# A change to a kernel

A Trainium2 kernel in raw Bass. Each change is traced through the code before it is run; then its result is given, and at the end why.

## The inputs

From the reference program:

~~~python
kernel_name = 'mk_xattn_ffn_d1_seqx_r8_f20e63'
_drawn_inputs = setup_inputs
def setup_inputs(seed: int=0):
    np.random.seed(seed)
    _w = jnp.asarray
    def _rec_inputs():
        import jax
        import jax.numpy as jnp
        _rk = jax.random.key(seed)
        x = -0.0002928 + 1 * jax.random.normal(jax.random.fold_in(_rk, 1), (16, 128, 256), jnp.float32)
        _lenS = 128 - jax.random.randint(jax.random.fold_in(_rk, 7), (16,), 0, max(1, 128 // 4) + 1, jnp.int32)
        _lenS2 = 128 - jax.random.randint(jax.random.fold_in(_rk, 8), (16,), 0, max(1, 128 // 4) + 1, jnp.int32)
        fside_S2_0 = -0.00337071 + 1.01897 * jax.random.normal(jax.random.fold_in(_rk, 11), (128,), jnp.float32)
        _ctx_2048P = jax.random.normal(jax.random.fold_in(_rk, 12), (16, 16, 256), jnp.float32)
        _ctx_2048c = jax.random.dirichlet(jax.random.fold_in(_rk, 512), 0.3 * jnp.ones((16,), jnp.float32), (16, 128))
        _ctx_2048t = jnp.einsum('bsk,bkd->bsd', _ctx_2048c, _ctx_2048P)
        _ctx_2048t = _ctx_2048t * jax.lax.rsqrt(jnp.mean(jnp.square(_ctx_2048t)) + 1e-12) * 0.953939
        ctx_2048 = 0.000675642 + 1.00031 * (_ctx_2048t + 0.3 * jax.random.normal(jax.random.fold_in(_rk, 612), (16, 128, 256), jnp.float32))
        return (x, fside_S2_0, ctx_2048)
    x, fside_S2_0, ctx_2048 = _rec_inputs()
    def _L0_xattn_setup():
        import jax, jax.numpy as jnp
        import numpy as np
        key = jax.random.key(seed)
        ks = jax.random.split(key, 5)
        B, D, L, NH = (2, 128, 256, 8)
        H = D // NH
        return {'v': jax.random.normal(ks[0], (B, D, L), jnp.float32), 'k': jax.random.normal(ks[1], (H, L), jnp.float32) * 0.1, 'bias': jax.random.normal(ks[2], (D,), jnp.float32), 'x1': jax.random.normal(ks[3], (B, D, L), jnp.float32), 'x2': jax.random.normal(ks[4], (B, D, L), jnp.float32), 'num_heads': NH}
    _L0_xattn_all = _L0_xattn_setup()
    _L0_xattn_in = {k: v for k, v in _L0_xattn_all.items() if k in ('k',)}
    del _L0_xattn_all
    def _L0_ffn_setup():
        import jax, jax.numpy as jnp
        import numpy as np
        E, TOPK, H, I = (8, 2, 256, 512)
        SOFTCAP = 30.0
        key = jax.random.key(seed)
        ks = jax.random.split(key, 5)
        s = 1.0 / np.sqrt(H)
        si = 1.0 / np.sqrt(I)
        return {'hidden_states': jax.random.normal(ks[0], (4, 256, H), jnp.float32), 'w_gate': jax.random.normal(ks[1], (H, E), jnp.float32) * s, 'w1': jax.random.normal(ks[2], (E, H, I), jnp.float32) * s, 'w3': jax.random.normal(ks[3], (E, H, I), jnp.float32) * s, 'w2': jax.random.normal(ks[4], (E, I, H), jnp.float32) * si}
    _L0_ffn_all = _L0_ffn_setup()
    _L0_ffn_in = {k: v for k, v in _L0_ffn_all.items() if k in ('w_gate', 'w1', 'w3', 'w2')}
    del _L0_ffn_all
    return {'x': x, 'fside_S2_0': fside_S2_0, 'ctx_2048': ctx_2048, 'L0_xattn_k': _L0_xattn_in['k'], 'L0_ffn_w_gate': _L0_ffn_in['w_gate'], 'L0_ffn_w1': _L0_ffn_in['w1'], 'L0_ffn_w3': _L0_ffn_in['w3'], 'L0_ffn_w2': _L0_ffn_in['w2']}
def setup_inputs(seed=0):
    import zlib
    import numpy as np
    out = dict(_drawn_inputs(seed))
    spreads = {}
    factors = {}
    for name, (base, spread) in spreads.items():
        noise = np.random.default_rng([zlib.crc32(name.encode()), seed]).standard_normal(out[name].shape)
        drawn = base * np.exp(spread * noise) if base else spread * noise
        out[name] = jnp.asarray(drawn.astype(out[name].dtype))
    for name, factor in factors.items():
        out[name] = (out[name] * factor).astype(out[name].dtype)
    return out
~~~

## The kernel

This version passes the check below. Parts that the changes do not touch are left out, as marked.

~~~python
from contextlib import ExitStack
import concourse.bass as bass
from concourse import mybir
P = 128
F32 = mybir.dt.float32
F32R = mybir.dt.float32r
I32 = mybir.dt.int32
ALU = mybir.AluOpType
ACT = mybir.ActivationFunctionType
AX = mybir.AxisListType
LN_EPS = 1e-5
SOFTCAP = 30.0
TOPK = 2
def xattn_ffn_kernel(nc, x, fside, ctx, k, w_gate, w1, w3, w2, out):
    B, D, L = x.shape
    H = k.shape[0]
    NH = D // H
    E = w_gate.shape[1]
    INNER = w1.shape[2]
    LB = L // P
    KB = INNER // P
    TOKENS = B * D
    CAP = TOKENS + P
    TILES = (TOPK * TOKENS + E * (P - 1)) // P
    SPARE = TILES - TOPK * TOKENS // P
    ROW = L + 2
    W_COL, ID_COL = L, L + 1
    CH = 512 // P
    NC = NH // CH
    assert B * NH == P and LB == 2 and NC == 2 and KB * P == 512 and H % 2 == 0
    kpad = nc.dram_tensor("kpad", (H, P + L), F32, kind="Internal").ap()
    regions = nc.dram_tensor("regions", (E * CAP + SPARE * P, ROW), F32, kind="Internal").ap()
    out_rows = out.rearrange("b d l -> (b d) l")
    def head_rows(t, h):
        return bass.AP(tensor=t.tensor, offset=h * (NH * L), ap=[[D * L, B], [L, NH], [1, L]])
    with ExitStack() as es:
        def sb(name, shape, dt=F32, scope=es):
            return scope.enter_context(nc.sbuf_tensor(name, shape, dt))
        def sem(name):
            return es.enter_context(nc.semaphore(name))
        def sems(name, n=2):
            return [sem(f"{name}{i}") for i in range(n)]
        ident = sb("ident", [P, P])
# ... lines 44 to 51 left out
        region = sb("region", [P, E])
# ... lines 53 to 67 left out
        flip = sb("flip", [P, P])
# ... lines 69 to 75 left out
        skip = sb("skip", [P, L])
        xn = sb("xn", [P, 2, L])
        st2 = sb("st2", [P, 2, 6])
        mv2 = sb("mv2", [P, 2, 2])
        ve2 = sb("ve2", [P, 2, 1])
# ... lines 81 to 86 left out
        tmax = sb("tmax", [P, 2])
        nbias = sb("nbias", [P, 2])
        ex = sb("ex", [P, 2, E])
        esum = sb("esum", [P, 2])
        rsum = sb("rsum", [P, 2])
        prob = sb("prob", [P, 2, E])
        best = sb("best", [P, 2, 8])
        best_at = sb("best_at", [P, 2, 8], mybir.dt.uint32)
# ... lines 95 to 99 left out
        pos = sb("pos", [P, 2, E])
        hpos = sb("hpos", [P, 2, TOPK, E])
        destf = sb("destf", [P, 2, TOPK])
        dest = sb("dest", [P, 4, TOPK], I32)
# ... lines 104 to 129 left out
            hank = sb("hank", [P, H, L], scope=mixing)
# ... lines 131 to 133 left out
            xr = sb("xr", [P, 4, L], scope=mixing)
            cr = sb("cr", [P, 4, L], scope=mixing)
            xhat = sb("xhat", [P, 2, L], scope=mixing)
            u = sb("u", [P, 2, L], scope=mixing)
            toep = sb("toep", [P, 2, L], scope=mixing)
            mixT = sb("mixT", [P, 2, LB, P], scope=mixing)
            base = sb("base", [P, 2, L], scope=mixing)
# ... lines 141 to 143 left out
        bank = [es.enter_context(nc.psum_tensor(f"bank{i}", [P, 512], F32)) for i in range(8)]
        conv_bank = [[bank[2 * m + c] for c in range(NC)] for m in range(LB)]
        vc_bank = bank[4]
        mix_bank = bank[5]
        skip_bank = bank[6]
# ... lines 149 to 163 left out
        s_diag = sem("s_diag")
        s_toepps = sem("s_toepps")
        s_toep = sem("s_toep")
        s_x, s_c = sems("s_x", 4), sems("s_c", 4)
        s_sum1, s_nm1, s_ssq1, s_ve1 = sem("s_sum1"), sem("s_nm1"), sem("s_ssq1"), sem("s_ve1")
        s_rstd1, s_nmr1, s_xhat = sem("s_rstd1"), sem("s_nmr1"), sem("s_xhat")
        s_st2 = sem("s_st2")
# ... lines 171 to 173 left out
        s_vcT = sem("s_vcT")
# ... lines 175 to 177 left out
        s_mixT = sem("s_mixT")
        s_mixps = sem("s_mixps")
        s_skps = sem("s_skps")
        s_skip, s_base = sem("s_skip"), sem("s_base")
        s_xn, s_mv2, s_rstd2, s_mv2a = sem("s_xn"), sem("s_mv2"), sem("s_rstd2"), sem("s_mv2a")
# ... lines 183 to 186 left out
        s_tmax, s_nb, s_ex = sem("s_tmax"), sem("s_nb"), sem("s_ex")
        s_rsum, s_prob = sem("s_rsum"), sem("s_prob")
        s_best, s_best_at, s_best_f = sem("s_best"), sem("s_best_at"), sem("s_best_f")
        s_hot, s_mask = sem("s_hot"), sem("s_mask")
        s_wt, s_msum_a, s_msum, s_rankps = sem("s_wt"), sem("s_msum_a"), sem("s_msum"), sem("s_rankps")
        s_pos, s_hpos, s_destf, s_dest = sem("s_pos"), sem("s_hpos"), sem("s_destf"), sem("s_dest")
# ... lines 193 to 209 left out
        TABLE_STEPS = 14
        def after(eng, s, n):
            if not (isinstance(n, int) and n <= 0):
                eng.wait_ge(s, n)
        def wait_apart(eng, *waits):
            for s, n in waits:
                eng.wait_ge(s, n)
            eng.sem_inc(s_apart[eng.engine], 1)
        def loads(eng, pair, n, q):
            after(eng, pair[q], (n - q) * 8 + 16)
        def scattered(eng, h, h4):
            if not (isinstance(h, int) and h < 0):
                eng.wait_ge(s_scat[h4], (h - h4) * 8 + 32)
        def steps(eng, step, lags, count, unroll=2):
            top = max(lags)
            lo = -(-max(top + 1, 2) // unroll) * unroll
            hi = lo + (count - lo) // unroll * unroll
            def live(t):
                return [0 <= t - g < count for g in lags]
            for t in range(lo):
                step(t, t % unroll, live(t))
            with eng.Fori(lo // unroll, hi // unroll) as i:
                for r in range(unroll):
                    step(i * unroll + r, r, [True] * len(lags))
            for t in range(hi, count + top):
                step(t, t % unroll, live(t))
        NORM, PREPARE, CONVOLVE, TO_ROWS, ROUTE, PLACE, SEND = range(7)
        def landed(eng, ring, h, h4):
            eng.wait_ge(ring[h4], (h - h4) * 4 + 16)
        def fill_behind(eng, part):
            eng.wait_ge(s_tab, 1)
            for e in range(part, E, 2):
                at = eng.value_load(fill_at[0:1, e:e + 1], min_val=e * CAP, max_val=e * CAP + TOKENS)
                eng.dma_start(regions[bass.ds(at, P), :], filler[:, :]).then_inc(s_fill[part], 16)
        CHUNKS = 2 * E
        def high_chunks(act, chunks):
            for n in chunks:
                act.activation(W13h[:, n // 2, n % 2], W13[:, n // 2, n % 2], ACT.Copy).then_inc(s_high, 1)
        def low_chunks(eng, chunks):
            for n in chunks:
                eng.wait_ge(s_high, n + 1)
                eng.tensor_tensor(W13l[:, n // 2, n % 2], W13[:, n // 2, n % 2], W13h[:, n // 2, n % 2].bitcast(F32),
                                  ALU.subtract).then_inc(s_low, 1)
        block = es.enter_context(nc.Block())
        @block.sync
        def _(sp):
            def load_x(h, q):
                after(sp, s_base, h - 3)
                after(sp, s_vcps, h - 3)
                sp.dma_start(xr[:, q, :], head_rows(x, h)).then_inc(s_x[q], 16)
                sp.dma_start(cr[:, q, :], head_rows(ctx, h)).then_inc(s_c[q], 16)
# ... lines 261 to 269 left out
            for n in range(4):
                sp.dma_start(hank[:, n * (H // 4):(n + 1) * (H // 4), :], bass.AP(
                    tensor=kpad.tensor, offset=n * (H // 4) * (P + L) + 1,
                    ap=[[1, P], [P + L, H // 4], [1, L]])).then_inc(s_diag, 16)
                if n == 0:
                    sp.wait_ge(s_diag, 16)
            def load_weights(e, part):
                if part == 0:
                    sp.dma_start(W13[:, bass.ds(e, 1), 0].rearrange("p e c n -> p (e c) n"), bass.AP(
                        tensor=w1.tensor, offset=e * (L * INNER),
                        ap=[[INNER, P], [P * INNER, LB], [1, INNER]])).then_inc(s_w, 16)
                else:
                    sp.dma_start(W13[:, bass.ds(e, 1), 1].rearrange("p e c n -> p (e c) n"), bass.AP(
                        tensor=w3.tensor, offset=e * (L * INNER),
                        ap=[[INNER, P], [P * INNER, LB], [1, INNER]])).then_inc(s_w, 16)
                    sp.dma_start(W2[:, bass.ds(e, 1)].rearrange("p e c n -> p (e c) n"), bass.AP(
                        tensor=w2.tensor, offset=e * (L * INNER),
                        ap=[[L, P], [P * L, KB], [1, L]])).then_inc(s_w, 16)
            def step(t, q, live):
                norm, to_rows = live
                if norm:
                    if not (isinstance(t, int) and t == 0):
                        load_x(t, q)
                    load_weights((t - q % 2) // 2, q % 2)
                if to_rows:
                    h, r = t - TO_ROWS, (q - TO_ROWS) % 2
                    sp.wait_ge(s_xn, h + 1)
                    sp.dma_start(head_rows(out, h), xn[:, r, :]).then_inc(s_xst[r], 16)
            steps(sp, step, [NORM, TO_ROWS], H, 4)
# ... lines 299 to 305 left out
            def tile(s, q, live):
                at = sp.value_load(tile_row[0:1, bass.ds(s, 1)], min_val=0, max_val=E * CAP + (SPARE - 1) * P)
                after(sp, s_meta, s - 1)
                after(sp, s_xTps, s - 1)
                sp.dma_start(xin[:, q, :], regions[bass.ds(at, P), :]).then_inc(s_xin[q], 16)
            steps(sp, tile, [0], TILES)
            for q in range(2):
                sp.wait_ge(s_add[q], (TILES + 1 - q) // 2 * 16)
        @block.gpsimd
        def _(pool):
# ... lines 316 to 342 left out
            LOW_AT = {H + 1: (0, 1), H + 2: (7,), H + 3: (8,), H + 5: (9, 10)}
            def step(t, q4, live):
# ... lines 345 to 347 left out
                def products(h, m):
                    pool.wait_ge(s_vcT, h + 1)
                    after(pool, s_conv, (h - 1) * LB * NC)
                    v = vcT[:, (q4 - PREPARE) % 4, 0, m, :].rearrange("p (b i) -> p i b", i=NH)
                    c = vcT[:, (q4 - PREPARE) % 4, 1, m, :].rearrange("p (b j) -> p b j", j=NH)
                    pool.tensor_tensor(kv[:, r, m],
                                       v.unsqueeze(3).to_broadcast([P, NH, B, NH]),
                                       c.unsqueeze(1).to_broadcast([P, NH, B, NH]),
                                       ALU.mult).then_inc(s_kv, 1)
                if prepare:
                    products(t - PREPARE, 0)
# ... lines 359 to 368 left out
                if send:
# ... lines 370 to 372 left out
                    pool.tensor_copy(rows[:, h4, :, ID_COL],
                                     out_row[:, bass.ds(h, 1)].to_broadcast([P, TOPK])).then_inc(s_id, 1)
                    wait_apart(pool, (s_id, h + 1), (s_dest, routed), (s_wt, routed), (s_rowB, h + 1))
                    for c in range(TOPK):
                        pool.indirect_dma_start(
# ... lines 378 to 385 left out
            def tile(s, q4, live):
                q = q4 % 2
                added = [] if isinstance(s, int) and s == 0 else [(s_add[1 - q], (s - 1 - (1 - q)) * 8 + 16)]
                wait_apart(pool, (s_ys, s + 1), (s_meta, s + 1), *added)
                pool.indirect_dma_start(
                    out=out_rows, out_offset=bass.IndirectOffsetOnAxis(ap=idx[q4][:, :], axis=0),
                    in_=ys[q][:, :], in_offset=None, bounds_check=TOKENS - 1, oob_is_err=False,
                    compute_op=ALU.add).then_inc(s_add[q], 16)
            steps(pool, tile, [0], TILES, 4)
        @block.scalar
        def _(act):
# ... lines 397 to 400 left out
            act.wait_ge(s_bias_ps, 1)
            act.activation(bias_pp[:, :], mix_bank[:, 0:H], ACT.Copy).then_inc(s_bias_pp, 1)
            act.wait_ge(s_bias_pp, 1)
            act.wait_ge(s_consts, 3)
            def step(t, q4, live):
# ... lines 406 to 408 left out
                if prepare:
                    h = t - PREPARE
                    act.wait_ge(s_vcps, h + 1)
                    after(act, s_z, (h - 3) * LB * NC)
                    act.activation(vcT[:, (q4 - PREPARE) % 4].rearrange("p a m t -> p (a m t)"), vc_bank[:, :], ACT.Copy).then_inc(s_vcT, 1)
                if gate:
                    h = t - ROUTE
                    act.wait_ge(s_xT2ps, h + 1)
                    after(act, s_logit, h - 1)
                    act.activation(xT2[:, q].rearrange("p m t -> p (m t)"), gate_bank[:, 0:L], ACT.Copy).then_inc(s_xT2, 1)
                    act.wait_ge(s_rowA, h + 1)
                    act.activation(rows[:, q4, 1, 0:L], rows[:, q4, 0, 0:L], ACT.Copy).then_inc(s_rowB, 1)
                if isinstance(t, int) and t == H + 3:
                    act.wait_ge(s_mixT, H * LB)
                    high_chunks(act, range(8, 9))
                if norm:
                    h = t
                    landed(act, s_x, h, q4)
                    act.activation(junk[:, :], xr[:, q4, :], ACT.Copy, accum_out=sum1[:, q, :]).then_inc(s_sum1, 1)
                    act.wait_ge(s_sum1, h + 1)
                    act.activation(nm1[:, q, :], sum1[:, q, :], ACT.Copy, scale=-1.0 / L).then_inc(s_nm1, 1)
                if gate:
                    h = t - ROUTE
                    act.wait_ge(s_logit, h + 1)
                    act.activation(th[:, q, :], gate_bank[:, L:L + E], ACT.Tanh, scale=1.0 / SOFTCAP).then_inc(s_th, 1)
                if isinstance(t, int) and t >= H:
                    if t == H:
                        act.wait_ge(s_w, 3 * E * 16)
                        act.wait_ge(s_toepps, H // 2)
                        high_chunks(act, range(0, 2))
                    if t == H + 1:
                        act.wait_ge(s_toepps, H)
                        high_chunks(act, range(2, 4))
                    if t == H + 2:
                        act.wait_ge(s_conv, H * LB * NC)
                        high_chunks(act, range(4, 8))
                if norm:
# ... lines 446 to 449 left out
                    act.wait_ge(s_ssq1, h + 1)
                    act.activation(ve1[:, q, :], ssq1[:, q, :], ACT.Copy, bias=LN_EPS, scale=1.0 / L).then_inc(s_ve1, 1)
                if prepare:
                    h = t - PREPARE
                    after(act, s_skps, h - 1)
                    act.activation(skip_mat[:, r, :], same_b[:, :, :].rearrange("p b j -> p (b j)"), ACT.Copy,
                                   scale=bias_pp[:, bass.ds(h, 1)]).then_inc(s_smat, 1)
                if gate and q == 1:
                    h = t - ROUTE
# ... lines 459 to 462 left out
                if norm:
                    h = t
                    act.wait_ge(s_rstd1, h + 1)
                    act.activation(nmr1[:, q, :], nm1[:, q, :], ACT.Copy, scale=rstd1[:, q, :]).then_inc(s_nmr1, 1)
                    act.wait_ge(s_nmr1, h + 1)
                    after(act, s_vcps, h - 1)
                    after(act, s_u, h - 1)
                    act.activation(xhat[:, q, :], xr[:, q4, :], ACT.Identity, bias=nmr1[:, q, :],
                                   scale=rstd1[:, q, :]).then_inc(s_xhat, 1)
                if to_rows:
                    h, h4 = t - TO_ROWS, (q4 - TO_ROWS) % 4
                    act.wait_ge(s_mv2, h + 1)
                    act.activation(nm2[:, r, :], mv2[:, r, 0:1], ACT.Copy, scale=-1.0).then_inc(s_nm2, 1)
                if to_rows:
                    h, h4 = t - TO_ROWS, (q4 - TO_ROWS) % 4
                    act.wait_ge(s_nm2, h + 1)
                    act.wait_ge(s_rstd2, h + 1)
                    act.activation(nmr2[:, r, :], nm2[:, r, :], ACT.Copy, scale=rstd2[:, r, :]).then_inc(s_nmr2, 1)
                    act.wait_ge(s_nmr2, h + 1)
                    act.wait_ge(s_xn, h + 1)
                    scattered(act, h - 4, h4)
                    act.activation(rows[:, h4, 0, 0:L], xn[:, r, :], ACT.Identity, bias=nmr2[:, r, :],
                                   scale=rstd2[:, r, :]).then_inc(s_rowA, 1)
                if prepare:
                    h = t - PREPARE
                    act.wait_ge(s_toepps, h + 1)
                    after(act, s_conv, (h - 1) * LB * NC)
                    act.activation(toep[:, r, :], skip_bank[:, L:2 * L], ACT.Copy).then_inc(s_toep, 1)
            steps(act, step, [NORM, PREPARE, TO_ROWS, ROUTE], H, 4)
            act.activation(silu0[:, :], neg_half[:, :], ACT.Silu)
            act.wait_ge(s_base, H)
            act.wait_ge(s_mixps, H)
            act.wait_ge(s_u, H)
            high_chunks(act, range(9, CHUNKS))
            fill_behind(act, 1)
            def tile(s, q4, live):
                q = q4 % 2
                now_x, now_h, now_y = live
                if now_x:
                    act.wait_ge(s_xTps, s + 1)
                    after(act, s_h3, s - 1)
                    after(act, s_xTl, s - 1)
                    act.activation(xTh[:, q].rearrange("p m t -> p (m t)"), xT_bank[:, 0:L], ACT.Copy).then_inc(s_xT, 1)
                if now_h:
                    n, r = s - 1, 1 - q
# ... lines 508 to 520 left out
        def _(dve):
            dve.memset(kin[:, 0:P], 0.0).then_inc(s_kzero, 1)
            dve.wait_ge(s_consts, 3)
            dve.tensor_copy(region[:, :], region_i[:, :]).then_inc(s_setup, 1)
            dve.tensor_copy(expert[:, :], expert_i[:, :]).then_inc(s_setup, 1)
            dve.tensor_copy(head_f[:, :], head_i[:, :]).then_inc(s_setup, 1)
# ... lines 527 to 533 left out
            dve.scalar_tensor_tensor(row0[:, :], pid_bf[:, :], float(D - NH), pid_f[:, :], ALU.mult,
                                     ALU.add).then_inc(s_setup, 1)
            dve.wait_ge(s_setup, 8)
            dve.tensor_scalar(out_row[:, :], head_f[:, :], row0[:, :], None, ALU.add).then_inc(s_setup, 1)
            def z_bank(h, h4, m, c):
                n = (m * NC + c)
                dve.wait_ge(s_conv, h * (LB * NC) + n + 1)
                cb = vcT[:, h4, 1, m, :].rearrange("p (b i) -> p i b", i=NH)[:, c * CH:(c + 1) * CH, :]
                dve.tensor_tensor(z[:, m, c * CH:(c + 1) * CH, :].rearrange("p i (b j) -> p i b j", b=B),
                                  conv_bank[m][c][:, :].rearrange("p (i b j) -> p i b j", i=CH, b=B),
                                  cb.unsqueeze(3).to_broadcast([P, CH, B, NH]), ALU.mult).then_inc(s_z, 1)
            def sum_i(h, q, m):
                dve.wait_ge(s_z, h * (LB * NC) + (m + 1) * NC)
                after(dve, s_mixps, h - 1)
                dve.tensor_reduce(mixT[:, q, m, :], z[:, m, :, :].rearrange("p i t -> p t i"), AX.X,
                                  ALU.add).then_inc(s_mixT, 1)
            LOW_AT = {H + 1: (2,), H + 2: range(3, 7)}
            def step(t, q4, live):
                prepare, convolve, to_rows, route, place = live
                q = q4 % 2
                r = 1 - q
                route = route and q == 1
                place = place and q == 0
                if to_rows:
                    z_bank(t - TO_ROWS, (q4 - TO_ROWS) % 4, 1, 1)
                if place:
                    h, a = t - PLACE, (q4 - PLACE) % 4 // 2
                    dve.wait_ge(s_mask, h + 1)
                    dve.tensor_tensor(msum_a[:, :], msum[:, a, :], mask[:, 0, :], ALU.add).then_inc(s_msum_a, 2)
                if to_rows:
                    sum_i(t - TO_ROWS, r, 1)
                if place:
                    h, a = t - PLACE, (q4 - PLACE) % 4 // 2
                    dve.wait_ge(s_msum_a, h + 1)
                    dve.tensor_tensor(msum[:, 1 - a, :], msum_a[:, :], mask[:, 1, :], ALU.add).then_inc(s_msum, 2)
                if prepare:
                    h, h4 = t - PREPARE, (q4 - PREPARE) % 4
                    dve.wait_ge(s_xhat, h + 1)
                    landed(dve, s_c, h, h4)
                    after(dve, s_skps, h - 1)
                    dve.tensor_tensor(u[:, r, :], xhat[:, r, :], cr[:, h4, :], ALU.mult).then_inc(s_u, 1)
                if convolve:
                    z_bank(t - CONVOLVE, (q4 - CONVOLVE) % 4, 0, 0)
                if place:
                    h = t - PLACE
                    dve.wait_ge(s_rankps, h + 1)
                    dve.tensor_tensor(pos[:, :, :], mix_bank[:, L:L + 2 * E].rearrange("p (a e) -> p a e", a=2),
                                      region[:, :].unsqueeze(1).to_broadcast([P, 2, E]), ALU.add).then_inc(s_pos, 2)
                if route:
                    h = t - ROUTE
                    dve.wait_ge(s_th, h + 1)
                    dve.tensor_reduce(tmax[:, :], th[:, :, :], AX.X, ALU.max).then_inc(s_tmax, 2)
                if to_rows:
                    h = t - TO_ROWS
                    dve.wait_ge(s_mixps, h + 1)
                    dve.wait_ge(s_base, h + 1)
                    after(dve, s_rowA, h - 1)
                    if not (isinstance(h, int) and h < 2):
                        loads(dve, s_xst, h - 2, r)
                    dve.tensor_tensor(xn[:, r, :], mix_bank[:, 0:L], base[:, r, :], ALU.add).then_inc(s_xn, 1)
                if place:
                    h = t - PLACE
                    dve.wait_ge(s_pos, h + 1)
                    dve.tensor_tensor(hpos[:, :, :, :], hot[:, :, :, :],
                                      pos[:, :, :].unsqueeze(2).to_broadcast([P, 2, TOPK, E]),
                                      ALU.mult).then_inc(s_hpos, 2)
                if route:
                    h = t - ROUTE
                    dve.wait_ge(s_tmax, h + 1)
                    dve.tensor_scalar(nbias[:, :], tmax[:, :], -SOFTCAP, None, ALU.mult).then_inc(s_nb, 2)
                if to_rows:
                    h = t - TO_ROWS
                    dve.wait_ge(s_xn, h + 1)
                    dve.bn_stats(st2[:, r, :], xn[:, r, :]).then_inc(s_st2, 1)
                if place:
                    h = t - PLACE
                    dve.wait_ge(s_hpos, h + 1)
                    dve.tensor_reduce(destf[:, :, :], hpos[:, :, :, :], AX.X, ALU.add).then_inc(s_destf, 2)
                if convolve:
                    z_bank(t - CONVOLVE, (q4 - CONVOLVE) % 4, 0, 1)
                if place:
                    h, h4 = t - PLACE, (q4 - PLACE) % 4
                    dve.wait_ge(s_destf, h + 1)
                    dve.tensor_copy(dest[:, h4 - 1:h4 + 1, :], destf[:, :, :]).then_inc(s_dest, 2)
                if route:
                    h = t - ROUTE
                    dve.wait_ge(s_ex, h + 1)
                    dve.reciprocal(rsum[:, :], esum[:, :]).then_inc(s_rsum, 2)
                if to_rows:
                    h = t - TO_ROWS
                    wait_apart(dve, (s_st2, h + 1))
                    dve.bn_aggr(mv2[:, r, :], st2[:, r, :]).then_inc(s_mv2, 1)
                if route:
                    h = t - ROUTE
                    dve.wait_ge(s_rsum, h + 1)
                    dve.tensor_tensor(prob[:, :, :], ex[:, :, :], rsum[:, :].unsqueeze(2).to_broadcast([P, 2, E]),
                                      ALU.mult).then_inc(s_prob, 2)
                if to_rows:
                    h = t - TO_ROWS
                    dve.wait_ge(s_mv2, h + 1)
                    dve.tensor_scalar(ve2[:, r, :], mv2[:, r, 1:2], LN_EPS, None, ALU.add).then_inc(s_mv2a, 1)
                if isinstance(t, int):
                    low_chunks(dve, LOW_AT.get(t, ()))
                if convolve:
                    h, h4 = t - CONVOLVE, (q4 - CONVOLVE) % 4
                    landed(dve, s_x, h, h4)
                    dve.wait_ge(s_skps, h + 1)
                    dve.wait_ge(s_toep, h + 1)
                    dve.tensor_tensor(skip[:, :], skip_bank[:, 0:L], cr[:, h4, :], ALU.mult).then_inc(s_skip, 1)
                if route:
                    h = t - ROUTE
                    wait_apart(dve, (s_prob, h + 1))
                    for a in range(2):
                        dve.max(best[:, a, :], prob[:, a, :]).then_inc(s_best, 1)
                if convolve:
                    h, h4 = t - CONVOLVE, (q4 - CONVOLVE) % 4
                    dve.wait_ge(s_skip, h + 1)
                    dve.tensor_tensor(base[:, q, :], skip[:, :], xr[:, h4, :], ALU.add).then_inc(s_base, 1)
                if route:
                    h = t - ROUTE
                    wait_apart(dve, (s_best, h + 1))
                    for a in range(2):
                        dve.max_index(best_at[:, a, :], best[:, a, :], prob[:, a, :]).then_inc(s_best_at, 1)
                if convolve:
                    sum_i(t - CONVOLVE, q, 0)
                if route:
                    h = t - ROUTE
                    dve.wait_ge(s_best_at, h + 1)
                    dve.tensor_copy(best_f[:, :, :], best_at[:, :, 0:TOPK]).then_inc(s_best_f, 2)
                if route:
                    h = t - ROUTE
                    dve.wait_ge(s_best_f, h + 1)
                    dve.tensor_tensor(hot[:, :, :, :], best_f[:, :, :].unsqueeze(3).to_broadcast([P, 2, TOPK, E]),
                                      expert[:, :].unsqueeze(1).unsqueeze(1).to_broadcast([P, 2, TOPK, E]),
                                      ALU.is_equal).then_inc(s_hot, 2)
                    dve.tensor_copy(rows[:, q4 - 1:q4 + 1, :, W_COL], best[:, :, 0:TOPK]).then_inc(s_wt, 2)
                if convolve:
                    z_bank(t - CONVOLVE, (q4 - CONVOLVE) % 4, 1, 0)
                if route:
                    h = t - ROUTE
                    dve.wait_ge(s_hot, h + 1)
                    after(dve, s_rankps, h - 1)
                    dve.tensor_tensor(mask[:, :, :], hot[:, :, 0, :], hot[:, :, 1, :], ALU.add).then_inc(s_mask, 2)
            steps(dve, step, [PREPARE, CONVOLVE, TO_ROWS, ROUTE, PLACE], H, 4)
            chain = [0]
            def link(ins):
                ins.then_inc(s_tab, 1)
                chain[0] += 1
                dve.wait_ge(s_tab, chain[0])
            dve.wait_ge(s_cnt, 1)
            cnt = skip_bank[0:1, 0:E]
            link(dve.tensor_tensor(fill_at[:, :], cnt, region[0:1, :], ALU.add))
            link(dve.tensor_scalar(nt_i[:, :], cnt, float(P - 1), None, ALU.add))
            link(dve.tensor_scalar(nt_s[:, :], nt_i[:, :], P.bit_length() - 1, None, ALU.logical_shift_right))
            link(dve.tensor_copy(nt[:, :], nt_s[:, :]))
            link(dve.tensor_tensor_scan(upto[:, :], one_row[:, :], nt[:, :], 0.0, ALU.mult, ALU.add))
            link(dve.tensor_tensor(past[:, :, :], tile_f[:, :].unsqueeze(2).to_broadcast([1, TILES, E]),
                                   upto[:, :].unsqueeze(1).to_broadcast([1, TILES, E]), ALU.is_ge))
            link(dve.tensor_tensor(past_nt[:, :, :], past[:, :, :],
                                   nt[:, :].unsqueeze(1).to_broadcast([1, TILES, E]), ALU.mult))
            link(dve.tensor_reduce(eid[:, :], past[:, :, :], AX.X, ALU.add))
            link(dve.tensor_reduce(first[:, :], past_nt[:, :, :], AX.X, ALU.add))
            link(dve.tensor_scalar(tile_expert[:, :], eid[:, :], float(E - 1), None, ALU.min))
            link(dve.tensor_tensor(inside[:, :], tile_f[:, :], first[:, :], ALU.subtract))
# ... lines 698 to 702 left out
            def tile(s, q4, live):
# ... lines 704 to 722 left out
                if now_h:
# ... lines 724 to 726 left out
                    after(dve, s_gTps, n - 1)
                    dve.tensor_tensor(gated[:, r, :], act1[:, r, :], h3_bank[r][:, :], ALU.mult).then_inc(s_gated, 1)
            steps(dve, tile, [0, 1, 2], TILES, 4)
        @block.tensor
        def _(pe):
            pe.wait_ge(s_consts, 3)
            pe.wait_ge(s_bias, 16)
            pe.transpose(mix_bank[:, 0:H], bias_rows[:, :, :].rearrange("h b i -> h (b i)"),
                         ident[0:H, 0:H]).then_inc(s_bias_ps, 1)
            pe.wait_ge(s_wg, 16)
            pe.wait_ge(s_bias_pp, 1)
            def conv(h, q, m, c):
                after(pe, s_z, (h - 1) * (LB * NC) + m * NC + c + 1)
                for n in range(m + 1):
                    mm = pe.matmul(conv_bank[m][c][:, :],
                                   toep[:, q, (m - n) * P:(m - n + 1) * P],
                                   kv[:, q, n, c * CH:(c + 1) * CH].rearrange("p i b j -> p (i b j)"),
                                   start=(n == 0), stop=(n == m))
                mm.then_inc(s_conv, 1)
            def step(t, q4, live):
                prepare, convolve, to_rows, gate, place = live
                q = q4 % 2
                r = 1 - q
                place = place and q == 0
                if prepare:
                    h, h4 = t - PREPARE, (q4 - PREPARE) % 4
                    pe.wait_ge(s_xhat, h + 1)
                    landed(pe, s_c, h, h4)
                    after(pe, s_vcT, h)
                    for a, src in ((0, xhat[:, r, :]), (1, cr[:, h4, :])):
                        for m in range(LB):
                            mm = pe.transpose(vc_bank[:, (a * LB + m) * P:(a * LB + m + 1) * P],
                                              src[:, m * P:(m + 1) * P], ident[:, :])
                    mm.then_inc(s_vcps, 1)
                if gate:
                    h, h4 = t - ROUTE, (q4 - ROUTE) % 4
                    pe.wait_ge(s_rowA, h + 1)
                    after(pe, s_th, h)
                    for m in range(LB):
                        mm = pe.transpose(gate_bank[:, m * P:(m + 1) * P], rows[:, h4, 0, m * P:(m + 1) * P], ident[:, :])
                    mm.then_inc(s_xT2ps, 1)
                if convolve:
                    h = t - CONVOLVE
                    pe.wait_ge(s_kv, (h + 1) * LB)
                    pe.wait_ge(s_toep, h + 1)
                    conv(h, q, 0, 0)
                if gate:
                    h = t - ROUTE
                    pe.wait_ge(s_xT2, h + 1)
                    for m in range(LB):
                        mm = pe.matmul(gate_bank[:, L:L + E], xT2[:, q, m, :], wg[:, m, :],
                                       start=(m == 0), stop=(m == LB - 1))
                    mm.then_inc(s_logit, 1)
                if place:
                    h, a = t - PLACE, (q4 - PLACE) % 4 // 2
                    pe.wait_ge(s_mask, h + 1)
                    after(pe, s_msum, h - 1)
                    pe.wait_ge(s_xn, h + 2 if gate else h + 1)
                    both = mix_bank[:, L:L + 2 * E].rearrange("p (a e) -> p a e", a=2)
                    pe.matmul(both, earlier[:, :], mask[:, :, :], start=True, stop=False)
                    pe.matmul(both, ones[:, :], msum[:, a, :].unsqueeze(1).to_broadcast([P, 2, E]), start=False, stop=False)
                    pe.matmul(mix_bank[:, L + E:L + 2 * E], ones[:, :], mask[:, 0, :], start=False,
                              stop=True).then_inc(s_rankps, 2)
                if convolve:
                    conv(t - CONVOLVE, q, 0, 1)
                if to_rows:
                    h = t - TO_ROWS
                    pe.wait_ge(s_mixT, (h + 1) * LB)
                    after(pe, s_xn, h)
                    after(pe, s_pos, h - 1 - q)
                    for m in range(LB):
                        mm = pe.transpose(mix_bank[:, m * P:(m + 1) * P], mixT[:, r, m, :], ident[:, :])
                    mm.then_inc(s_mixps, 1)
                if convolve:
                    conv(t - CONVOLVE, q, 1, 0)
                    conv(t - CONVOLVE, q, 1, 1)
                if prepare:
                    h = t - PREPARE
                    pe.wait_ge(s_u, h + 1)
                    after(pe, s_skip, h)
                    pe.wait_ge(s_smat, h + 1)
                    pe.matmul(skip_bank[:, 0:L], skip_mat[:, r, :], u[:, r, :], start=True, stop=True).then_inc(s_skps, 1)
                    after(pe, s_toep, h)
                    if isinstance(h, int) and h < 4:
                        pe.wait_ge(s_diag, 16 if h == 0 else 4 * 16)
                    pe.matmul(skip_bank[:, L:2 * L], flip[:, :], hank[:, bass.ds(h, 1), :].rearrange("p a l -> p (a l)"),
                              start=True, stop=True).then_inc(s_toepps, 1)
            steps(pe, step, [PREPARE, CONVOLVE, TO_ROWS, ROUTE, PLACE], H, 4)
            pe.wait_ge(s_msum, H)
            pe.wait_ge(s_pos, H)
            pe.matmul(skip_bank[:, 0:E], ones[:, :], msum[:, H // 2 % 2, :], start=True, stop=True).then_inc(s_cnt, 1)
            pe.wait_ge(s_w, 3 * E * 16)
            pe.wait_ge(s_low, CHUNKS)
            pe.wait_ge(s_tab, TABLE_STEPS)
            pe.wait_ge(s_z, H * LB * NC)
            def products(out, r, e, which):
                for m in range(LB):
                    high = W13h[:, bass.ds(e, 1), which, m, :]
                    low = W13l[:, bass.ds(e, 1), which, m, :]
                    for x_part, w_part in ((xTh, high), (xTh, low), (xTl, high)):
                        mm = pe.matmul(out, x_part[:, r, m, :], w_part,
                                       start=(m == 0 and w_part is high and x_part is xTh),
                                       stop=(m == LB - 1 and x_part is xTl))
                return mm
            def tile(s, q4, live):
                q = q4 % 2
                now_x, now_h, now_y = live
                if now_x:
                    loads(pe, s_xin, s, q)
                    after(pe, s_xTl, s)
                    for m in range(LB):
                        mm = pe.transpose(xT_bank[:, m * P:(m + 1) * P], xin[:, q, m * P:(m + 1) * P], ident[:, :])
                    mm.then_inc(s_xTps, 1)
                if now_h:
                    n, r = s - 1, 1 - q
# ... lines 842 to 846 left out
                if now_y:
# ... lines 848 to 850 left out
                    for m in range(KB):
                        mm = pe.transpose(gT_bank[:, m * P:(m + 1) * P], gated[:, q, m * P:(m + 1) * P], ident[:, :])
                    mm.then_inc(s_gTps, 1)
                if now_h:
                    n, r = s - 1, 1 - q
                    after(pe, s_gated, n - 1)
                    products(h3_bank[r][:, :], r, e, 1).then_inc(s_h3, 1)
                if now_y:
# ... lines 859 to 862 left out
                    for m in range(KB):
                        mm = pe.matmul(y_bank[q][:, 0:L], gT[:, q, m, :],
                                       W2[:, bass.ds(e, 1), m, :], start=(m == 0), stop=(m == KB - 1))
                    mm.then_inc(s_y, 1)
            steps(pe, tile, [0, 1, 2], TILES, 4)
_INS = ['x', 'fside_S2_0', 'ctx_2048', 'L0_xattn_k', 'L0_ffn_w_gate', 'L0_ffn_w1', 'L0_ffn_w3', 'L0_ffn_w2']
_OUTS = [((16, 128, 256), 'float32')]
def kernel(**inputs):
# ... lines 871 to 876 left out
    for name in _INS:
        a = _np.ascontiguousarray(inputs[name])
        arrays[f"in_{name}_dram"] = a
        args.append(nc.dram_tensor(f"in_{name}_dram", a.shape, _mybir.dt.from_np(a.dtype), kind="ExternalInput").ap())
    for i, (shape, dtype) in enumerate(_OUTS):
        dt = _mybir.dt.from_np(_np.dtype(dtype))
        args.append(nc.dram_tensor(f"out_{i}_dram", shape, dt, kind="ExternalOutput").ap())
# ... lines 884 to 888 left out
~~~

## The check

Each version is built for the chip and then run in the instruction-level simulator with its race detector on. The run must end, and the outputs must be finite and agree with the reference within bounds. A version can fail by a data race, a semaphore race, a deadlock, NaN or inf, wrong values, a read of memory that it has not written, or a refusal by the build. The simulator fills memory that was never written with NaN and refuses most reads of bytes that still belong to an earlier tile.

## Change 1, to the kernel above

~~~diff
--- before.py
+++ after.py
@@ -487,7 +487,7 @@
                     h = t - PREPARE
                     act.wait_ge(s_toepps, h + 1)
                     after(act, s_conv, (h - 1) * LB * NC)
-                    act.activation(toep[:, r, :], skip_bank[:, L:2 * L], ACT.Copy).then_inc(s_toep, 1)
+                    act.activation(toep[:, r, :], vc_bank[:, 0:L], ACT.Copy).then_inc(s_toep, 1)
             steps(act, step, [NORM, PREPARE, TO_ROWS, ROUTE], H, 4)
             act.activation(silu0[:, :], neg_half[:, :], ACT.Silu)
             act.wait_ge(s_base, H)
@@ -574,11 +574,6 @@
                     dve.tensor_tensor(u[:, r, :], xhat[:, r, :], cr[:, h4, :], ALU.mult).then_inc(s_u, 1)
                 if convolve:
                     z_bank(t - CONVOLVE, (q4 - CONVOLVE) % 4, 0, 0)
-                if place:
-                    h = t - PLACE
-                    dve.wait_ge(s_rankps, h + 1)
-                    dve.tensor_tensor(pos[:, :, :], mix_bank[:, L:L + 2 * E].rearrange("p (a e) -> p a e", a=2),
-                                      region[:, :].unsqueeze(1).to_broadcast([P, 2, E]), ALU.add).then_inc(s_pos, 2)
                 if route:
                     h = t - ROUTE
                     dve.wait_ge(s_th, h + 1)
@@ -591,6 +586,61 @@
                     if not (isinstance(h, int) and h < 2):
                         loads(dve, s_xst, h - 2, r)
                     dve.tensor_tensor(xn[:, r, :], mix_bank[:, 0:L], base[:, r, :], ALU.add).then_inc(s_xn, 1)
+                if route:
+                    h = t - ROUTE
+                    dve.wait_ge(s_tmax, h + 1)
+                    dve.tensor_scalar(nbias[:, :], tmax[:, :], -SOFTCAP, None, ALU.mult).then_inc(s_nb, 2)
+                if to_rows:
+                    h = t - TO_ROWS
+                    dve.wait_ge(s_xn, h + 1)
+                    dve.bn_stats(st2[:, r, :], xn[:, r, :]).then_inc(s_st2, 1)
+                if convolve:
+                    z_bank(t - CONVOLVE, (q4 - CONVOLVE) % 4, 0, 1)
+                if route:
+                    h = t - ROUTE
+                    dve.wait_ge(s_ex, h + 1)
+                    dve.reciprocal(rsum[:, :], esum[:, :]).then_inc(s_rsum, 2)
+                if to_rows:
+                    h = t - TO_ROWS
+                    wait_apart(dve, (s_st2, h + 1))
+                    dve.bn_aggr(mv2[:, r, :], st2[:, r, :]).then_inc(s_mv2, 1)
+                if route:
+                    h = t - ROUTE
+                    dve.wait_ge(s_rsum, h + 1)
+                    dve.tensor_tensor(prob[:, :, :], ex[:, :, :], rsum[:, :].unsqueeze(2).to_broadcast([P, 2, E]),
+                                      ALU.mult).then_inc(s_prob, 2)
+                if to_rows:
+                    h = t - TO_ROWS
+                    dve.wait_ge(s_mv2, h + 1)
+                    dve.tensor_scalar(ve2[:, r, :], mv2[:, r, 1:2], LN_EPS, None, ALU.add).then_inc(s_mv2a, 1)
+                if isinstance(t, int):
+                    low_chunks(dve, LOW_AT.get(t, ()))
+                if convolve:
+                    h, h4 = t - CONVOLVE, (q4 - CONVOLVE) % 4
+                    landed(dve, s_x, h, h4)
+                    dve.wait_ge(s_skps, h + 1)
+                    dve.tensor_tensor(skip[:, :], skip_bank[:, 0:L], cr[:, h4, :], ALU.mult).then_inc(s_skip, 1)
+                if route:
+                    h = t - ROUTE
+                    wait_apart(dve, (s_prob, h + 1))
+                    for a in range(2):
+                        dve.max(best[:, a, :], prob[:, a, :]).then_inc(s_best, 1)
+                if convolve:
+                    h, h4 = t - CONVOLVE, (q4 - CONVOLVE) % 4
+                    dve.wait_ge(s_skip, h + 1)
+                    dve.tensor_tensor(base[:, q, :], skip[:, :], xr[:, h4, :], ALU.add).then_inc(s_base, 1)
+                if place:
+                    h = t - PLACE
+                    dve.wait_ge(s_rankps, h + 1)
+                    dve.tensor_tensor(pos[:, :, :], mix_bank[:, L:L + 2 * E].rearrange("p (a e) -> p a e", a=2),
+                                      region[:, :].unsqueeze(1).to_broadcast([P, 2, E]), ALU.add).then_inc(s_pos, 2)
+                if route:
+                    h = t - ROUTE
+                    wait_apart(dve, (s_best, h + 1))
+                    for a in range(2):
+                        dve.max_index(best_at[:, a, :], best[:, a, :], prob[:, a, :]).then_inc(s_best_at, 1)
+                if convolve:
+                    sum_i(t - CONVOLVE, q, 0)
                 if place:
                     h = t - PLACE
                     dve.wait_ge(s_pos, h + 1)
@@ -599,65 +649,6 @@
                                       ALU.mult).then_inc(s_hpos, 2)
                 if route:
                     h = t - ROUTE
-                    dve.wait_ge(s_tmax, h + 1)
-                    dve.tensor_scalar(nbias[:, :], tmax[:, :], -SOFTCAP, None, ALU.mult).then_inc(s_nb, 2)
-                if to_rows:
-                    h = t - TO_ROWS
-                    dve.wait_ge(s_xn, h + 1)
-                    dve.bn_stats(st2[:, r, :], xn[:, r, :]).then_inc(s_st2, 1)
-                if place:
-                    h = t - PLACE
-                    dve.wait_ge(s_hpos, h + 1)
-                    dve.tensor_reduce(destf[:, :, :], hpos[:, :, :, :], AX.X, ALU.add).then_inc(s_destf, 2)
-                if convolve:
-                    z_bank(t - CONVOLVE, (q4 - CONVOLVE) % 4, 0, 1)
-                if place:
-                    h, h4 = t - PLACE, (q4 - PLACE) % 4
-                    dve.wait_ge(s_destf, h + 1)
-                    dve.tensor_copy(dest[:, h4 - 1:h4 + 1, :], destf[:, :, :]).then_inc(s_dest, 2)
-                if route:
-                    h = t - ROUTE
-                    dve.wait_ge(s_ex, h + 1)
-                    dve.reciprocal(rsum[:, :], esum[:, :]).then_inc(s_rsum, 2)
-                if to_rows:
-                    h = t - TO_ROWS
-                    wait_apart(dve, (s_st2, h + 1))
-                    dve.bn_aggr(mv2[:, r, :], st2[:, r, :]).then_inc(s_mv2, 1)
-                if route:
-                    h = t - ROUTE
-                    dve.wait_ge(s_rsum, h + 1)
-                    dve.tensor_tensor(prob[:, :, :], ex[:, :, :], rsum[:, :].unsqueeze(2).to_broadcast([P, 2, E]),
-                                      ALU.mult).then_inc(s_prob, 2)
-                if to_rows:
-                    h = t - TO_ROWS
-                    dve.wait_ge(s_mv2, h + 1)
-                    dve.tensor_scalar(ve2[:, r, :], mv2[:, r, 1:2], LN_EPS, None, ALU.add).then_inc(s_mv2a, 1)
-                if isinstance(t, int):
-                    low_chunks(dve, LOW_AT.get(t, ()))
-                if convolve:
-                    h, h4 = t - CONVOLVE, (q4 - CONVOLVE) % 4
-                    landed(dve, s_x, h, h4)
-                    dve.wait_ge(s_skps, h + 1)
-                    dve.wait_ge(s_toep, h + 1)
-                    dve.tensor_tensor(skip[:, :], skip_bank[:, 0:L], cr[:, h4, :], ALU.mult).then_inc(s_skip, 1)
-                if route:
-                    h = t - ROUTE
-                    wait_apart(dve, (s_prob, h + 1))
-                    for a in range(2):
-                        dve.max(best[:, a, :], prob[:, a, :]).then_inc(s_best, 1)
-                if convolve:
-                    h, h4 = t - CONVOLVE, (q4 - CONVOLVE) % 4
-                    dve.wait_ge(s_skip, h + 1)
-                    dve.tensor_tensor(base[:, q, :], skip[:, :], xr[:, h4, :], ALU.add).then_inc(s_base, 1)
-                if route:
-                    h = t - ROUTE
-                    wait_apart(dve, (s_best, h + 1))
-                    for a in range(2):
-                        dve.max_index(best_at[:, a, :], best[:, a, :], prob[:, a, :]).then_inc(s_best_at, 1)
-                if convolve:
-                    sum_i(t - CONVOLVE, q, 0)
-                if route:
-                    h = t - ROUTE
                     dve.wait_ge(s_best_at, h + 1)
                     dve.tensor_copy(best_f[:, :, :], best_at[:, :, 0:TOPK]).then_inc(s_best_f, 2)
                 if route:
@@ -669,6 +660,14 @@
                     dve.tensor_copy(rows[:, q4 - 1:q4 + 1, :, W_COL], best[:, :, 0:TOPK]).then_inc(s_wt, 2)
                 if convolve:
                     z_bank(t - CONVOLVE, (q4 - CONVOLVE) % 4, 1, 0)
+                if place:
+                    h = t - PLACE
+                    dve.wait_ge(s_hpos, h + 1)
+                    dve.tensor_reduce(destf[:, :, :], hpos[:, :, :, :], AX.X, ALU.add).then_inc(s_destf, 2)
+                if place:
+                    h, h4 = t - PLACE, (q4 - PLACE) % 4
+                    dve.wait_ge(s_destf, h + 1)
+                    dve.tensor_copy(dest[:, h4 - 1:h4 + 1, :], destf[:, :, :]).then_inc(s_dest, 2)
                 if route:
                     h = t - ROUTE
                     dve.wait_ge(s_hot, h + 1)
@@ -752,7 +751,7 @@
                     h, h4 = t - PREPARE, (q4 - PREPARE) % 4
                     pe.wait_ge(s_xhat, h + 1)
                     landed(pe, s_c, h, h4)
-                    after(pe, s_vcT, h)
+                    after(pe, s_toep, h)
                     for a, src in ((0, xhat[:, r, :]), (1, cr[:, h4, :])):
                         for m in range(LB):
                             mm = pe.transpose(vc_bank[:, (a * LB + m) * P:(a * LB + m + 1) * P],
@@ -777,40 +776,41 @@
                         mm = pe.matmul(gate_bank[:, L:L + E], xT2[:, q, m, :], wg[:, m, :],
                                        start=(m == 0), stop=(m == LB - 1))
                     mm.then_inc(s_logit, 1)
+                if convolve:
+                    conv(t - CONVOLVE, q, 0, 1)
+                if to_rows:
+                    h = t - TO_ROWS
+                    pe.wait_ge(s_mixT, (h + 1) * LB)
+                    after(pe, s_xn, h)
+                    after(pe, s_pos, h - 2 + q)
+                    for m in range(LB):
+                        mm = pe.transpose(mix_bank[:, m * P:(m + 1) * P], mixT[:, r, m, :], ident[:, :])
+                    mm.then_inc(s_mixps, 1)
+                if convolve:
+                    conv(t - CONVOLVE, q, 1, 0)
                 if place:
                     h, a = t - PLACE, (q4 - PLACE) % 4 // 2
                     pe.wait_ge(s_mask, h + 1)
                     after(pe, s_msum, h - 1)
-                    pe.wait_ge(s_xn, h + 2 if gate else h + 1)
+                    pe.wait_ge(s_xn, h + 1 + to_rows + gate)
                     both = mix_bank[:, L:L + 2 * E].rearrange("p (a e) -> p a e", a=2)
                     pe.matmul(both, earlier[:, :], mask[:, :, :], start=True, stop=False)
                     pe.matmul(both, ones[:, :], msum[:, a, :].unsqueeze(1).to_broadcast([P, 2, E]), start=False, stop=False)
                     pe.matmul(mix_bank[:, L + E:L + 2 * E], ones[:, :], mask[:, 0, :], start=False,
                               stop=True).then_inc(s_rankps, 2)
                 if convolve:
-                    conv(t - CONVOLVE, q, 0, 1)
-                if to_rows:
-                    h = t - TO_ROWS
-                    pe.wait_ge(s_mixT, (h + 1) * LB)
-                    after(pe, s_xn, h)
-                    after(pe, s_pos, h - 1 - q)
-                    for m in range(LB):
-                        mm = pe.transpose(mix_bank[:, m * P:(m + 1) * P], mixT[:, r, m, :], ident[:, :])
-                    mm.then_inc(s_mixps, 1)
-                if convolve:
-                    conv(t - CONVOLVE, q, 1, 0)
                     conv(t - CONVOLVE, q, 1, 1)
                 if prepare:
                     h = t - PREPARE
+                    pe.wait_ge(s_vcT, h + 1)
+                    if isinstance(h, int) and h < 4:
+                        pe.wait_ge(s_diag, 16 if h == 0 else 4 * 16)
+                    pe.matmul(vc_bank[:, 0:L], flip[:, :], hank[:, bass.ds(h, 1), :].rearrange("p a l -> p (a l)"),
+                              start=True, stop=True).then_inc(s_toepps, 1)
                     pe.wait_ge(s_u, h + 1)
                     after(pe, s_skip, h)
                     pe.wait_ge(s_smat, h + 1)
                     pe.matmul(skip_bank[:, 0:L], skip_mat[:, r, :], u[:, r, :], start=True, stop=True).then_inc(s_skps, 1)
-                    after(pe, s_toep, h)
-                    if isinstance(h, int) and h < 4:
-                        pe.wait_ge(s_diag, 16 if h == 0 else 4 * 16)
-                    pe.matmul(skip_bank[:, L:2 * L], flip[:, :], hank[:, bass.ds(h, 1), :].rearrange("p a l -> p (a l)"),
-                              start=True, stop=True).then_inc(s_toepps, 1)
             steps(pe, step, [PREPARE, CONVOLVE, TO_ROWS, ROUTE, PLACE], H, 4)
             pe.wait_ge(s_msum, H)
             pe.wait_ge(s_pos, H)
~~~

### Trace

1. The hunks, in diff order:
 - ACT: the `toep` copy reads `vc_bank[:, 0:L]` in place of `skip_bank[:, L:2 * L]`.
 - DVE: the `pos`, `hpos`, `destf` and `dest` blocks move later in the step. The skip product loses `wait_ge(s_toep, h + 1)`.
 - PE: the vc transposes wait on `s_toep` in place of `s_vcT`.
 - PE: the place matmuls (`s_rankps`) move behind the `mix_bank` transposes and conv(1,0). Their xn wait becomes `h + 1 + to_rows + gate`, and the transposes' wait becomes `after(pe, s_pos, h - 2 + q)`.
 - PE: the flip/hank matmul writes `vc_bank[:, 0:L]` after `wait_ge(s_vcT, h + 1)`, ahead of the skip matmul. Its `after(pe, s_toep, h)` goes.

2. Does the shared `vc_bank` lose data? For head 0 (t=1), PE transposes fill 512 columns and raise `s_vcps` to 1. ACT copies all 512 columns and raises `s_vcT` to 1. PE waits for `s_vcT` 1, writes columns 0..255 with `start=True`, and raises `s_toepps` to 1. ACT waits for that, copies, and raises `s_toep` to 1. At t=2 the head 1 transposes wait for `s_toep` 1. Each handover of the bank carries a wait, so reuse and bank sharing are both ordered.

3. Can that chain block? ACT's vcT copy stands at the top of its step and needs `s_vcps` plus `s_z` for head h-3; neither depends on the toep copy of the same head. The toep copy is last in the ACT step. PE reaches the hank matmul at the end of its step. No cycle appears in t=1 or t=2.

4. Does the removed `s_toep` wait on DVE expose the skip product? It kept ACT's read of `skip_bank[:, L:2L]` away from DVE's read of the same bank. ACT now reads bank 4 instead. In the head loop, `skip_bank` is written by the skip matmul, behind `after(pe, s_skip, h)`, and read after `s_skps`. That closes it.

5. What values does `s_pos` take? `NORM..SEND = range(7)` gives TO_ROWS=3, ROUTE=4, PLACE=5. Place runs only with `q == 0`, so on even t. At t=5 it is off; at t=6, h=1, and `pos` increments by 2. So `s_pos` becomes 2 in step 6, 4 in step 8, generally t-4 in even step t. It ends at 16 = H, agreeing with the final `pe.wait_ge(s_pos, H)`. Some gpsimd lines are left out, but this total leaves no room for a further increment.

6. Check of the old wait `h - 1 - q`, h = t-3. At t=5 it is 2-1-1 = 0, skipped. At t=6 it is 3-1-0 = 2, and the place matmuls of step 6 stood ahead of the transposes, so DVE could supply 2. At t=7 it is 4-1-1 = 2. This matches step 5.

7. The new wait is `h - 2 + q`. At t=3 (h=0, q=1) it is -1, skipped. At t=4 (h=1, q=0) it is -1, skipped. At t=5 (h=2, q=1) it is 1. Is anything able to raise `s_pos` to 1 by then? `after` skips only `n <= 0`, so PE executes `wait_ge(s_pos, 1)`. The first `pos` instruction is in DVE step 6, behind `dve.wait_ge(s_rankps, h + 1)` = 2. `s_rankps` first rises in the PE place block of step 6, which PE's own stream puts after the step 5 transposes. PE waits for DVE, and DVE needs a later PE instruction.

8. Could parity be off, with q not equal to 1 at t=5? `steps(..., H, 4)` has top=5 and lo=8, so t=0..7 are unrolled with q4 = t % 4; t=5 gives q4=1, q=1. `to_rows` is live, since 0 <= 2 < 16. The wait is real. The even case fails as well: at t=6 it asks for 1, while step 6's own place block now follows the transposes. At t=7 it asks for 3 when only 2 can exist.

9. DVE meanwhile: in step 5 its `xn` for head 2 waits `s_mixps` 3, supplied only by the blocked transposes. ACT stops on counts derived from these. No other engine can release PE.

10. Remaining places. The xn wait in the place block at t=6 is 1+1+1+1 = 4, meaning head 3, whose transposes come earlier in the same PE step; that count is consistent. The moved `hpos`/`destf`/`dest` blocks keep their waits, and `hpos` still reads `hot` before the same step's route rewrites it; route and place also fall on opposite parities.

11. Weighing: the `vc_bank` reuse is ordered, and no race was found in steps 0 to 4. The `s_pos` threshold cannot be met in PE step 5 on any schedule. The forecast is a hang with PE waiting on `s_pos`.

Verdict before the run: it deadlocks (chance of passing: 3 in 100).

### Result

The version deadlocked.

~~~text
DeadlockException: Deadlock detected!
simulate(): machine quiescent with 35 timeline(s) still parked — deadlock:
  core 0 I-1016: parked on SemWait { wait: SyncWait { sync_type: semaphore, id: 155, ant_name: Some("s_nb"), wait_mode: sem_ge_imm, wait_value: Some(2), wait_reg: None }, receive_overhead_ns: 8 }
  core 0 I-1758: parked on SemWait { wait: SyncWait { sync_type: semaphore, id: 138, ant_name: Some("s_mixps"), wait_mode: sem_ge_imm, wait_value: Some(3), wait_reg: None }, receive_overhead_ns: 11 }
  core 0 I-2734: parked on SemWait { wait: SyncWait { sync_type: semaphore, id: 168, ant_name: Some("s_pos"), wait_mode: sem_ge_imm, wait_value: Some(1), wait_reg: None }, receive_overhead_ns: 29 }
[cut]
~~~

## Trying a fix

Steps 7 and 8 found this fault: the `s_pos` wait for 1 at I-2734 is PE's in step 5, and DVE's `s_mixps` 3 waits behind it. The repair must count only earlier pos blocks: t-6 in even steps, t-5 in odd, thus `h - 3 + q`.

~~~diff
--- before.py
+++ after.py
@@ -783,5 +783,5 @@
                     pe.wait_ge(s_mixT, (h + 1) * LB)
                     after(pe, s_xn, h)
-                    after(pe, s_pos, h - 2 + q)
+                    after(pe, s_pos, h - 3 + q)
                     for m in range(LB):
                         mm = pe.transpose(mix_bank[:, m * P:(m + 1) * P], mixT[:, r, m, :], ident[:, :])
~~~

The wait is now skipped through t=6 and asks for 2 at t=7 and 8, then 4 at t=9, all supplied by earlier place blocks. Odd steps still hold the transposes behind the preceding `pos` read. At t=20, where no transposes remain, `s_mask` orders the place matmuls behind that read. Left-out code around `vc_bank` or Pool's send block could hide a second fault, but the printed handovers agree, so a pass is likely. Chance of passing: 88 in 100.

The patched version passed the check.

The run confirms that PE and DVE get past the parked waits and that the outputs agree with the reference; the patched version was not run on a chip. The patch cures the fault, since the wait counts only earlier pos blocks, and it still covers the preceding `pos` read of `mix_bank`. It gives up no part of the change. Moving the PE place block back ahead of the transposes would not be enough: step 5 has no place block, so the wait for 1 there would still not be met.

## Why change 1 failed

The deciding rule comes from the code: a wait must be met by an increment that does not depend on what follows it. Before the change the wait was `h - 1 - q`, with the place matmuls ahead of the transposes, so an even step could count its own place block. A chip would hang too, because its semaphores would be waited on in the same way.

The trace in hindsight. The forecast was right, and step 7 decided it, with step 8 confirming the parity. The threshold of 1 at t=5 and the total of 16 in step 5 hold on recounting.

Step 3 is off by one in a detail: `after(act, s_z, (h - 3) * LB * NC)` is met once heads 0 to h-4 are done, so it waits for head h-4, which held the same `vcT` slot, and not for head h-3. Its conclusion stands.

Step 4 gives half of what the removed `s_toep` wait did: it also kept PE's hank matmul, which wrote `skip_bank[:, L:2 * L]`, ahead of DVE's read of that bank. That write has moved to `vc_bank` as well, so the conclusion stands.

Step 5 goes too far where it says that the total leaves no room for a further increment: `pe.wait_ge(s_pos, H)` asks for at least 16, and a larger count would meet it too. The message's parked wait for 1 settles that doubt for step 5 of the loop. The patched version's pass agrees with steps 2 to 4 that the `vc_bank` reuse and the dropped `s_toep` wait raise no objection in the simulator; neither hunk was run alone.

To carry over. When a producer block moves behind a wait in the same engine's stream, recompute that wait's threshold for each parity in the first live steps. Check that the count asked for can be reached by increments that depend on nothing behind the wait, whichever engine makes them.
